# A change to a kernel

A Trainium2 kernel in raw Bass. Each change is traced through the code before it is run; then its result is given, and at the end why.

## The inputs

From the reference program:

~~~python
kernel_name = 'mk_vit_tower_d2_tok_img256_r4_8f6474'
~~~

The reference program's inputs, by name, type and shape:

~~~text
x: float32 [128, 1, 64, 1000]
L0_tok_weight: float32 [1600, 64]
L0_tok_bias: float32 [64]
L0_attn_Wq: float32 [64, 64]
L0_attn_Wk: float32 [64, 64]
L0_attn_Wv: float32 [64, 64]
L0_attn_Wo: float32 [64, 64]
L0_ffn_router_w1: float32 [64, 32]
L0_ffn_router_b1: float32 [32]
L0_ffn_router_w2: float32 [32, 6]
L0_ffn_router_b2: float32 [6]
L0_ffn_expert_w1: float32 [6, 64, 64]
L0_ffn_expert_b1: float32 [6, 64]
L0_ffn_expert_w2: float32 [6, 64, 64]
L0_ffn_expert_b2: float32 [6, 64]
L0_ffn_expert_w3: float32 [6, 64, 64]
L0_ffn_expert_b3: float32 [6, 64]
L1_attn_Wq_comp: float32 [64, 64]
L1_attn_Wkv_comp: float32 [64, 64]
L1_attn_Wqc: float32 [64, 48]
L1_attn_Wqr: float32 [64, 16]
L1_attn_Wkc: float32 [64, 48]
L1_attn_Wkr: float32 [64, 16]
L1_attn_Wv: float32 [64, 64]
L1_ffn_router_w: float32 [8, 64]
L1_ffn_w1: float32 [8, 64, 64]
L1_ffn_b1: float32 [8, 64]
L1_ffn_w2: float32 [8, 64, 64]
L1_ffn_b2: float32 [8, 64]
~~~

## The kernel

This version passes the check below. Parts that the changes do not touch are left out, as marked.

~~~python
from contextlib import ExitStack
import concourse.bass as bass
import numpy as np
from concourse import mybir
F32 = mybir.dt.float32
F32R = mybir.dt.float32r
BF16 = mybir.dt.bfloat16
ALU = mybir.AluOpType
ACT = mybir.ActivationFunctionType
AX_X = mybir.AxisListType.X
B = 128
R = 64
T = 1000
PW, SW = 25, 12
L = (T - PW) // SW + 1
D = 64
G = 8
NG = B // G
NPAIR = G // 2
HALF = NPAIR * L
E0, E1 = 6, 8
EP = 8
RH = 32
ROPE0 = 48
EPS = 1e-5
BIG = 1e30
CP = 32
# ... lines 28 to 34 stand in the diff
def constants():
    l = np.arange(L)
    count = np.maximum(l, 1).astype(np.float32)
    relu_mask = (l[:, None] <= l[None, :]).astype(np.float32) / count[None, :]
    causal_bias = np.where(l[None, :] <= l[:, None], 0.0, -BIG).astype(np.float32)
    half = (D - ROPE0) // 2
    theta = (np.float32(1.0) / np.power(np.float32(10000.0), np.arange(half, dtype=np.float32) / np.float32(half))).astype(np.float32)
    angle = (np.arange(L, dtype=np.float32)[:, None] * theta[None, :]).astype(np.float32)
    cos, sin = np.cos(angle).astype(np.float32), np.sin(angle).astype(np.float32)
    rope_c, rope_s = np.ones((2, D, L), np.float32), np.zeros((2, D, L), np.float32)
    for i in range(half):
        rope_c[:, ROPE0 + 2 * i] = rope_c[:, ROPE0 + 2 * i + 1] = cos[:, i]
        rope_s[:, ROPE0 + 2 * i] = -sin[:, i]
        rope_s[:, ROPE0 + 2 * i + 1] = sin[:, i]
    out = {
        "c_ident": np.eye(128, dtype=np.float32),
        "c_relu_mask": relu_mask,
        "c_causal_bias": causal_bias,
        "c_rope_c": rope_c.reshape(2 * D, L),
        "c_rope_s": rope_s.reshape(2 * D, L),
    }
    for tag, E in (("0", E0), ("1", E1)):
        sel = np.zeros((2, 2, CP, E // 2, 2, D), np.float32)
        part = np.zeros((3, CP, 3), np.float32)
        for i in range(3):
            part[i, :, i] = 1.0
# ... lines 61 to 63 left out
        out["c_part" + tag] = part.reshape(NR, 3)
        out["c_first" + tag] = np.tile((E - np.arange(E)).astype(np.float32), (L, 1))
    return out
def in_groups(step, first=0):
    for g in range(first, NG):
        step(g)
def exists(g):
    return 0 <= g < NG
# ... lines 72 to 74 left out
class Chain:
    def __init__(self, eng, sem):
        self.eng, self.sem, self.k = eng, sem, 0
    def mark(self, ins):
        ins.then_inc(self.sem, 1)
# ... lines 80 to 83 left out
    def __call__(self, ins):
        self.mark(ins)
# ... lines 86 to 88 left out
def slots(t, g):
    return t[:, g * G:g * G + G, :]
def slot(t, g, b):
    return t[:, g * G + b, :]
def column(t, g, b):
    return t[:, g * G + b:g * G + b + 1]
def build(nc, A, out):
    with ExitStack() as ctx:
        def sb(name, shape, dt=F32):
            return ctx.enter_context(nc.sbuf_tensor(name, shape, dt))
        psum = ctx.enter_context(nc.psum_tensor("bank", [128, 8, 512], F32))
        banks = [psum[:, i, :] for i in range(8)]
        h = sb("h", [L, B, D])
        stats = sb("stats", [L, B, 6])
        mean = sb("mean", [L, B])
        rstd = sb("rstd", [L, B])
        tmp = sb("tmp", [L, 3, B])
        centred = sb("centred", [L, G, D])
        ident = sb("ident", [128, 128])
        ident16 = sb("ident16", [128, 128], BF16)
        def sem(name):
            return ctx.enter_context(nc.semaphore(name))
# ... lines 111 to 119 stand in the diff
        stage_rope_attention(nc, banks, h, stats, ident, attn[1], norm[2], norm[3], Z)
        stage_moe(nc, psum, h, stats, ident, ident16, 1, moe[1], norm[3], None, Z, out)
def zeroed_tiles(sb, sem):
    Z = Tiles()
    Z.z = [sb(f"z{p}", [128, NPAIR, 2, L]) for p in (0, 1)]
    Z.v = [sb(f"v{p}", [128, NPAIR * 2 * D]) for p in range(4)]
    Z.pt = [sb(f"pt{p}", [128, G, L]) for p in (0, 1)]
    Z.cp = sb("cp", [L, 2 * G, 3, CP], BF16)
    Z.ct = [sb(f"ct{p}", [128, G, L], BF16) for p in (0, 1)]
# ... lines 129 to 171 stand in the diff
                    W.clear(pool)
                for f in range(AHEAD):
                    following.normalise(pool, f)
            @block.scalar
            def _(act):
                for s in (0, 1):
                    act.dma_start(weight[s * R:(s + 1) * R, :, :], w).then_inc(weights, 16)
                for s in (0, 1):
# ... lines 180 to 195 stand in the diff
                def turn(u):
                    if u == 0:
                        pe.wait_ge(consts, 3 * 16)
                    if u >= 1:
                        pe.wait_ge(stored, u)
                    for s in (0, 1):
                        pe.wait_ge(activated, 2 * u + 1 + s)
# ... lines 203 to 229 stand in the diff
                    if u in MULTIPLY_IN:
                        k = MULTIPLY_IN.index(u)
                        for i in (0, 1):
                            attn[i].multiply(pe, k, banks[6 + i])
# ... lines 234 to 266 stand in the diff
                        k = MULTIPLY_IN.index(u)
                        for i in (0, 1):
                            attn[i].place(dve, k, banks[6 + i])
                    if u in PREPARE_IN:
# ... lines 271 to 277 stand in the diff
        self.h, self.stats, self.mean, self.rstd, self.tmp, self.centred = shared
        self.xn = xn
        self.delay = delay
        self.own, self.varied = sem(name + "_own"), sem(name + "_varied")
        self.rooted, self.scaled = sem(name + "_rooted"), sem(name + "_scaled")
        self.shifted, self.normed = sem(name + "_shifted"), sem(name + "_normed")
        self.k = 0
    def link(self, dve, ins):
        self.k += 1
        ins.then_inc(self.own, 1)
        dve.wait_ge(self.own, self.k)
    def vary(self, dve, half):
        cols = slice(half * B // 2, (half + 1) * B // 2)
        even, odd = self.stats[:, cols, 1], self.stats[:, cols, 4]
        var, d, q = (self.tmp[:, i, cols] for i in range(3))
        n = D // 2
        self.link(dve, dve.tensor_tensor(d, even, odd, ALU.subtract))
        self.link(dve, dve.scalar_tensor_tensor(var, d, float(n * n) / D / D, d, ALU.mult, ALU.mult))
        self.link(dve, dve.tensor_tensor(q, self.stats[:, cols, 2], self.stats[:, cols, 5], ALU.add))
        self.link(dve, dve.scalar_tensor_tensor(var, q, 1.0 / D, var, ALU.mult, ALU.add))
        dve.tensor_scalar(var, var, EPS, None, ALU.add).then_inc(self.varied, 1)
        self.link(dve, dve.tensor_tensor(d, even, odd, ALU.add))
        self.link(dve, dve.tensor_scalar(self.mean[:, cols], d, 0.5, None, ALU.mult))
    def root(self, act, half):
        cols = slice(half * B // 2, (half + 1) * B // 2)
        act.wait_ge(self.varied, half + 1)
        act.activation(self.rstd[:, cols], self.tmp[:, 0, cols], ACT.Sqrt).then_inc(self.rooted, 1)
    def invert(self, dve, half):
        cols = slice(half * B // 2, (half + 1) * B // 2)
        var, d, q = (self.tmp[:, i, cols] for i in range(3))
        rstd = self.rstd[:, cols]
# ... lines 309 to 311 left out
        self.link(dve, dve.tensor_tensor(q, d, d, ALU.mult))
        self.link(dve, dve.tensor_tensor(q, q, var, ALU.mult))
        self.link(dve, dve.tensor_scalar(q, q, -0.5, 1.5, ALU.mult, ALU.add))
        dve.tensor_tensor(rstd, d, q, ALU.mult).then_inc(self.scaled, 1)
    def rows(self, g):
        return self.xn[g % 3][:].rearrange("p (b d) -> p b d", d=D)
    def normalise(self, pool, g):
        pool.wait_ge(self.scaled, 2 if g >= NG // 2 else 1)
        wait(pool, self.normed, g)
        mean, rstd = (t[:, G * g:G * g + G].unsqueeze(2) for t in (self.mean, self.rstd))
        pool.tensor_tensor(self.centred[:], slots(self.h, g), mean.broadcast_to([L, G, D]), ALU.subtract).then_inc(self.shifted, 1)
        pool.wait_ge(self.shifted, g + 1)
        pool.tensor_tensor(self.rows(g), self.centred[:], rstd.broadcast_to([L, G, D]), ALU.mult).then_inc(self.normed, 1)
    @staticmethod
    def after_dve(dve, g, mine, following):
        if mine is not None and g == 0:
            for b in range(G):
                ins = dve.bn_stats(slot(mine.stats, NG - 1, b), slot(mine.h, NG - 1, b))
            mine.link(dve, ins)
# ... lines 331 to 334 left out
        if following is not None and g == 10:
            if mine is not None:
                dve.wait_ge(mine.normed, NG // 2)
            following.vary(dve, 0)
        if following is not None and g == 12:
            following.invert(dve, 0)
    @staticmethod
    def after_act(act, g, mine, following):
        if mine is not None and g == 1 + mine.delay:
            mine.root(act, 1)
        if following is not None and g == 11:
            following.root(act, 0)
def relu_weights(nc, A, sb, sem, ident):
# ... lines 348 to 353 left out
    loaded, cleared, in_bank, placed = sem("ra_loaded"), sem("ra_cleared"), sem("ra_in_bank"), sem("ra_placed")
# ... lines 355 to 357 left out
    def load(eng):
        for i, n in enumerate(("L0_attn_Wq", "L0_attn_Wk", "L0_attn_Wv", "L0_attn_Wo")):
            eng.dma_start(raw[:, i, :], A[n]).then_inc(loaded, 16)
        eng.dma_start(W.mask[:], A["c_relu_mask"]).then_inc(loaded, 16)
    def multiply(pe, k, bank):
        if k == 0:
            pe.wait_ge(loaded, 5 * 16)
            for s in (0, 1):
                pe.matmul(bank[s * D:(s + 1) * D, s * D:(s + 1) * D], raw[:, 0, :], raw[:, 1, :], start=True, stop=True)
            pe.transpose(bank[0:D, 3 * D:4 * D], raw[:, 3, :], ident[0:D, 0:D]).then_inc(in_bank, 1)
# ... lines 368 to 380 left out
    W.clear, W.load, W.multiply, W.place = clear, load, multiply, place
    return W
def rope_weights(nc, A, sb, sem, ident):
# ... lines 384 to 389 left out
    W.bias = sb("sa_bias", [L, L])
    loaded, cleared, in_bank, placed = sem("sa_loaded"), sem("sa_cleared"), sem("sa_in_bank"), sem("sa_placed")
    def clear(pool):
        pool.memset(W.w[:], 0.0).then_inc(cleared, 1)
    def load(eng):
        for i, n in enumerate(("L1_attn_Wq_comp", "L1_attn_Wkv_comp")):
            eng.dma_start(comp[:, i, :], A[n]).then_inc(loaded, 16)
        for i, n in enumerate(("L1_attn_Wqc", "L1_attn_Wkc")):
            eng.dma_start(heads[:, i, 0:ROPE0], A[n]).then_inc(loaded, 16)
        for i, n in enumerate(("L1_attn_Wqr", "L1_attn_Wkr")):
            eng.dma_start(heads[:, i, ROPE0:D], A[n]).then_inc(loaded, 16)
        eng.dma_start(heads[:, 2, :], A["L1_attn_Wv"]).then_inc(loaded, 16)
        eng.dma_start(W.rope[:, 0, :], A["c_rope_c"]).then_inc(loaded, 16)
        eng.dma_start(W.rope[:, 1, :], A["c_rope_s"]).then_inc(loaded, 16)
        eng.dma_start(W.bias[:], A["c_causal_bias"]).then_inc(loaded, 16)
    def multiply(pe, k, bank):
        if k == 0:
            pe.wait_ge(loaded, 10 * 16)
            for i in (0, 1):
                mm = pe.transpose(bank[0:D, D * i:D * i + D], comp[:, i, :], ident[0:D, 0:D])
# ... lines 410 to 416 left out
    def place(dve, k, bank):
# ... lines 418 to 422 left out
        for s in (0, 1):
            rows, cols = slice(s * D, (s + 1) * D), slice(s * D, (s + 1) * D)
            for i, at in ((0, 0), (1, 1), (2, 4)):
                dve.tensor_copy(W.w[rows, at, cols], bank[rows, D * i:D * i + D])
# ... lines 427 to 429 left out
    W.clear, W.load, W.multiply, W.place = clear, load, multiply, place
    return W
def stage_relu_attention(nc, banks, h, stats, ident, W, mine, following, Z):
    with ExitStack() as ctx:
        def sb(name, shape, dt=F32):
            return ctx.enter_context(nc.sbuf_tensor(name, shape, dt))
        def sem(name):
            return ctx.enter_context(nc.semaphore("ra_" + name))
        xt = [sb(f"ra_xt{p}", [128, HALF]) for p in (0, 1)]
        x_bank, q_bank, v_bank, s_bank, o_bank = banks[0], banks[1], banks[2], banks[3:5], banks[5:7]
# ... lines 440 to 450 left out
        added = sem("added")
        with nc.Block() as block:
            @block.gpsimd
            def _(pool):
# ... lines 455 to 457 left out
                def step(f):
                    wait(pool, x_turned, f - 2)
                    mine.normalise(pool, f)
                in_groups(step, AHEAD)
# ... lines 462 to 468 left out
                for f in range(AHEAD):
                    following.normalise(pool, f)
            @block.scalar
            def _(act):
                def copy_x(g):
                    act.wait_ge(x_turned, g + 1)
                    act.activation(xt[g % 2][:], x_bank[:, 0:HALF], ACT.Copy).then_inc(x_ready, 1)
                def copy_qv(g):
# ... lines 477 to 480 left out
                    for s in (0, 1):
                        rows = slice(s * D, (s + 1) * D)
                        act.activation(qz[g % 2][rows, :, s, :], q_bank[rows, 0:HALF].rearrange("p (j l) -> p j l", l=L), ACT.Copy).then_inc(q_ready, 1)
# ... lines 484 to 487 left out
                    act.activation(v[g % 3][0:L, :], v_bank[0:L, :], ACT.Copy).then_inc(v_ready, 1)
# ... lines 489 to 491 left out
                def step(g):
                    if exists(g + 2):
                        copy_x(g + 2)
                    if exists(g + 1):
                        copy_qv(g + 1)
                    LayerNorm.after_act(act, g, mine, following)
                in_groups(step)
            @block.tensor
            def _(pe):
                def turn(g):
                    pe.wait_ge(normed, g + 1)
                    wait(pe, x_ready, g)
                    for j in range(NPAIR):
                        mm = pe.transpose(x_bank[:, L * j:L * j + L], mine.rows(g)[:, 2 * j:2 * j + 2, :], ident[0:L, 0:L])
                    mm.then_inc(x_turned, 1)
                def project(g):
                    pe.wait_ge(x_ready, g + 1)
                    wait(pe, q_ready, 2 * g)
                    pe.matmul(q_bank[:, 0:HALF], W.qk[:], xt[g % 2][:], start=True, stop=True).then_inc(q_done, 1)
                    wait(pe, v_ready, g)
                    for j in range(NPAIR):
                        mm = pe.matmul(v_bank[0:L, 128 * j:128 * j + 128], xt[g % 2][:, L * j:L * j + L], W.vo[:], start=True, stop=True)
                    mm.then_inc(v_done, 1)
                def mix(g):
                    pe.wait_ge(v_ready, g + 1)
                    pe.wait_ge(weighed, 2 * g + 2)
                    wait(pe, added, g - 1)
# ... lines 519 to 524 left out
                def step(g):
                    pe.wait_ge(q_ready, 2 * g + 2)
                    for c in (0, 1):
                        wait(pe, weighed, 2 * g - 1 + c)
                        for j in (2 * c, 2 * c + 1):
                            mm = pe.matmul(s_bank[c][0:L, (j % 2) * 2 * L:(j % 2 + 1) * 2 * L], xt[g % 2][:, L * j:L * j + L],
                                           qz[g % 2][:, j, :, :], start=True, stop=True)
                        mm.then_inc(scored, 1)
                    if exists(g + 2):
                        turn(g + 2)
                    if exists(g + 1):
                        project(g + 1)
                    if exists(g - 1):
                        mix(g - 1)
                in_groups(step)
                mix(NG - 1)
            @block.vector
            def _(dve):
# ... lines 543 to 545 left out
                def add(g):
                    dve.wait_ge(mixed, g + 1)
                    dve.tensor_tensor(slots(h, g), o_bank[g % 2][0:L, :].rearrange("p (b d) -> p b d", d=D), slots(h, g), ALU.add).then_inc(added, 1)
                def statistics(g):
                    dve.wait_ge(added, g + 1)
                    for b in range(G):
                        dve.bn_stats(slot(stats, g, b), slot(h, g, b))
                def step(g):
                    for c in (0, 1):
                        dve.wait_ge(scored, 2 * g + 1 + c)
                        wait(dve, mixed, g - 1)
                        dve.scalar_tensor_tensor(
                            pt[g % 2][0:L, NPAIR * c:NPAIR * c + NPAIR, :], s_bank[c][0:L, 0:HALF].rearrange("p (b l) -> p b l", l=L), 0.0,
                            W.mask[:].unsqueeze(1).broadcast_to([L, NPAIR, L]), ALU.max, ALU.mult).then_inc(weighed, 1)
                    if exists(g - 2):
                        statistics(g - 2)
                    if exists(g - 1):
                        add(g - 1)
                    LayerNorm.after_dve(dve, g, mine, following)
# ... lines 565 to 567 left out
def stage_rope_attention(nc, banks, h, stats, ident, W, mine, following, Z):
    with ExitStack() as ctx:
        def sb(name, shape, dt=F32):
            return ctx.enter_context(nc.sbuf_tensor(name, shape, dt))
        def sem(name):
            return ctx.enter_context(nc.semaphore("sa_" + name))
        w, rope, bias = W.w, W.rope, W.bias
# ... lines 575 to 608 left out
        shared = sem("shared")
        scaled = sem("scaled")
        added = sem("added")
        SCALE = float(D) ** -0.5
        with nc.Block() as block:
            @block.gpsimd
            def _(pool):
# ... lines 616 to 619 left out
                def rotate(g):
# ... lines 621 to 625 left out
                    pool.tensor_tensor(q[p][:], turn_c[:, 0], turn_s[:, 0], ALU.add).then_inc(rotated, 1)
                    pool.wait_ge(rotated, 3 * g + 1)
                    for s in (0, 1):
                        ins = pool.tensor_tensor(kz[p][s * D:(s + 1) * D, :, s, :], turn_c[s * D:(s + 1) * D, 1],
                                                 turn_s[s * D:(s + 1) * D, 1], ALU.add)
                        ins.then_inc(rotated, 1)
                def step(g):
                    rotate(g)
                    if exists(g + 3):
                        normal(g + 3)
                    else:
                        f = g + 3 - NG
                        pool.wait_ge(rotated, 3 * g + 3)
                        following.normalise(pool, f)
                        pool.wait_ge(following.normed, f + 1)
                in_groups(step)
            @block.scalar
            def _(act):
                def copy_x(g):
                    act.wait_ge(x_turned, g + 1)
                    act.activation(xt[g % 2][:], xo_bank[:, 0:HALF], ACT.Copy).then_inc(x_ready, 1)
                def copy_v(g):
                    act.wait_ge(v_done, g + 1)
                    wait(act, mixed, g - 3)
                    act.activation(v[g % 4][0:L, :], v_bank[0:L, :], ACT.Copy).then_inc(v_ready, 1)
                def copy_p(g):
                    act.wait_ge(p_turned, g + 1)
                    wait(act, mixed, g - 1)
                    for c in (0, 1):
                        act.activation(pt[g % 2][0:L, NPAIR * c:NPAIR * c + NPAIR, :], p_bank[c][0:L, 0:HALF].rearrange("p (b l) -> p b l", l=L),
                                       ACT.Copy).then_inc(p_ready, 1)
                def raise_(g):
                    act.wait_ge(shifted, g + 1)
                    wait(act, p_turned, g - 1)
                    wait(act, shared, g - 1)
# ... lines 661 to 669 left out
                def step(g):
                    if exists(g - 1):
                        copy_p(g - 1)
                    if exists(g + 3):
                        copy_x(g + 3)
                    raise_(g)
                    if exists(g + 2):
                        copy_v(g + 2)
                    LayerNorm.after_act(act, g, mine, following)
# ... lines 679 to 681 left out
            def _(pe):
# ... lines 683 to 735 left out
                def step(g):
                    if exists(g + 1):
                        score(g)
                    if exists(g - 1):
                        turn_p(g - 1)
                    if g == NG - 2:
                        score(NG - 1)
                    if exists(g + 3):
                        turn(g + 3)
                    if exists(g + 2):
                        project(g + 2)
                    if exists(g - 1):
                        mix(g - 1)
                    if exists(g + 2):
                        project_v(g + 2)
# ... lines 751 to 754 left out
            def _(dve):
                def rope_parts(g):
                    dve.wait_ge(qk_done, g + 1)
                    wait(dve, rotated, 3 * g)
                    for i in (0, 1):
                        ins = dve.tensor_tensor(turn_c[:, i], qk_bank[i][:, 0:HALF].rearrange("p (j l) -> p j l", l=L),
                                                rope[:, 0, :].unsqueeze(1).broadcast_to([128, NPAIR, L]), ALU.mult)
                    ins.then_inc(cos_done, 1)
                    dve.wait_ge(sw_done, g + 1)
                    for i in (0, 1):
                        ins = dve.tensor_tensor(turn_s[:, i], sw_bank[i][:, 0:HALF].rearrange("p (j l) -> p j l", l=L),
                                                rope[:, 1, :].unsqueeze(1).broadcast_to([128, NPAIR, L]), ALU.mult)
                    ins.then_inc(sin_done, 1)
                def mask(g):
                    for c in (0, 1):
                        dve.wait_ge(scored, 2 * g + 1 + c)
                        dve.tensor_tensor(masked[g % 2][:, NPAIR * c:NPAIR * c + NPAIR, :], s_bank[c][0:L, 0:HALF].rearrange("p (b l) -> p b l", l=L),
                                          bias[:].unsqueeze(1).broadcast_to([L, NPAIR, L]), ALU.add).then_inc(biased, 1)
# ... lines 773 to 775 left out
                    dve.tensor_scalar(low[g % 2][:], top[:], -SCALE, None, ALU.mult).then_inc(shifted, 1)
                def add(g):
                    dve.wait_ge(raised, G * g + G)
                    dve.reciprocal(share[:], total[g % 2][:]).then_inc(shared, 1)
                    dve.wait_ge(shared, g + 1)
                    dve.wait_ge(mixed, g + 1)
                    dve.tensor_tensor(mixed_sb[:], xo_bank[0:L, :].rearrange("p (b d) -> p b d", d=D),
                                      share[:].unsqueeze(2).broadcast_to([L, G, D]), ALU.mult).then_inc(scaled, 1)
                    dve.wait_ge(scaled, g + 1)
                    dve.tensor_tensor(slots(h, g), mixed_sb[:], slots(h, g), ALU.add).then_inc(added, 1)
                def statistics(g):
                    dve.wait_ge(added, g + 1)
# ... lines 788 to 791 left out
                def step(g):
                    if exists(g + 1):
                        mask(g)
                    if g == NG - 2:
                        mask(NG - 1)
                    if exists(g + 2):
                        rope_parts(g + 2)
                    if exists(g - 2):
                        statistics(g - 2)
                    if exists(g - 1):
                        add(g - 1)
                    LayerNorm.after_dve(dve, g, mine, following)
# ... lines 804 to 806 left out
def moe_weights(nc, A, sb, sem, layer):
    last = layer == 1
    E = E1 if last else E0
# ... lines 810 to 821 left out
    W.part = sb(tag + "part", [NR, 3])
    W.sel_raw = sb(tag + "sel_raw", [128, NP * 128])
    W.sel = sb(tag + "sel", [128, NP * 128], BF16)
    W.first = sb(tag + "first", [L, E])
# ... lines 826 to 830 left out
    W.loaded, W.cleared, W.prepared = sem(tag + "loaded"), sem(tag + "cleared"), sem(tag + "prepared")
# ... lines 832 to 837 left out
    def load(eng):
        def get(dst, src):
            W.n_loads += 1
            eng.dma_start(dst, src).then_inc(W.loaded, 16)
        w_in, b_in = A["L1_ffn_w1" if last else "L0_ffn_expert_w1"], A["L1_ffn_b1" if last else "L0_ffn_expert_b1"]
        w_out, b_out = A["L1_ffn_w2" if last else "L0_ffn_expert_w3"], A["L1_ffn_b2" if last else "L0_ffn_expert_b3"]
        eng.wait_ge(W.cleared, len(zeroed))
        with nc.allow_non_contiguous_dma(reason="small biases"):
            for s in (0, 1):
                get(W.w1[s * D:(s + 1) * D, :, :], w_in.rearrange("e d h -> d e h"))
                get(W.b1[s * D:(s + 1) * D, :], b_in.rearrange("(k e) h -> e h k", e=2)[s])
                get(W.wo[s * D:(s + 1) * D, :, :], w_out.rearrange("(k e) h d -> e h k d", e=2)[s])
            for r in range(3):
                for i in range(3):
                    get(W.bo_raw[r * CP + i * EP:r * CP + i * EP + E, :], b_out)
            get(W.part[:], A[f"c_part{layer}"])
            get(W.sel_raw[:], A[f"c_sel{layer}"])
            get(W.first[:], A[f"c_first{layer}"])
            for s in (0, 1):
                if last:
                    get(W.wr[s * D:(s + 1) * D, s * EP:s * EP + E], A["L1_ffn_router_w"].rearrange("e d -> d e"))
                else:
                    get(W.wr[s * D:(s + 1) * D, s * RH:(s + 1) * RH], A["L0_ffn_router_w1"])
                    get(W.b2[s * D:(s + 1) * D, :], A["L0_ffn_expert_b2"].rearrange("(k e) h -> e h k", e=2)[s])
                    get(W.br1[s * RH:(s + 1) * RH, :], A["L0_ffn_router_b1"].rearrange("(r a) -> r a", a=1))
                    get(W.wr2[s * RH:(s + 1) * RH, s * EP:s * EP + E], A["L0_ffn_router_w2"])
                    get(W.wr2[2 * RH:2 * RH + 1, s * EP:s * EP + E], A["L0_ffn_router_b2"].rearrange("(a e) -> a e", a=1))
            if not last:
                for e in range(E):
                    s = e % 2
                    get(W.w2[s * D:(s + 1) * D, e // 2, s * D:(s + 1) * D], A["L0_ffn_expert_w2"][e])
    def prepare(dve):
        done = 0
        def link(ins):
            nonlocal done
            done += 1
            ins.then_inc(W.prepared, 1)
            dve.wait_ge(W.prepared, done)
        dve.wait_ge(W.loaded, W.n_loads * 16)
        link(dve.tensor_copy(W.sel[:], W.sel_raw[:]))
        for j in range(3):
            src = W.bo_raw if j == 0 else W.bo_rest
# ... lines 880 to 887 left out
    W.clear, W.load, W.prepare = clear, load, prepare
    return W
def stage_moe(nc, psum, h, stats, ident, ident16, layer, W, mine, following, Z, out):
    last = layer == 1
    E = E1 if last else E0
# ... lines 893 to 901 left out
    with ExitStack() as ctx:
        def sb(name, shape, dt=F32):
            return ctx.enter_context(nc.sbuf_tensor(f"m{layer}_{name}", shape, dt))
        def sem(name):
            return ctx.enter_context(nc.semaphore(f"m{layer}_{name}"))
# ... lines 907 to 945 left out
        added = sem("added")
        chain = sem("chain")
        sent = [sem(f"sent{p}") for p in (0, 1)] if last else None
        with nc.Block() as block:
            @block.sync
            def _(sp):
                if last:
                    dst = out.rearrange("b l d -> l b d")
                    def step(g):
                        sp.wait_ge(added, g + 1)
                        sp.dma_start(dst[:, G * g:G * g + G, :], fin[g % 2][:]).then_inc(sent[g % 2], 16)
                    in_groups(step)
                    for p in (0, 1):
                        sp.wait_ge(sent[p], NG // 2 * 16)
            @block.gpsimd
            def _(pool):
                def step(f):
                    wait(pool, x_turned, f - 2)
                    mine.normalise(pool, f)
# ... lines 965 to 970 left out
            def _(act):
                def copy_x(f):
# ... lines 973 to 977 left out
                    act.activation(xt[f % len(xt)][:], front[:, 0:HALF], ACT.Copy).then_inc(x_ready, 1)
                def router_hidden(f):
                    act.wait_ge(r_done, f + 1)
                    wait(act, routed, f)
                    act.activation(rh[0:2 * RH, :], front[0:2 * RH, 0:HALF], ACT.Relu, bias=W.br1[:]).then_inc(r_ready, 1)
# ... lines 983 to 991 left out
                def combine(g):
                    act.wait_ge(c_turned, g + 1)
                    wait(act, o_done, g - 1)
                    act.activation(ct[g % 2][0:NR, :, :], back[0:NR, 0:G * L // 2].bitcast(BF16).rearrange("p (b l) -> p b l", l=L),
                                   ACT.Copy).then_inc(c_ready, 1)
                def hidden1(g, k):
# ... lines 998 to 1000 left out
                    act.activation(h1[n % RING][:], h1_bank, ACT.Gelu if last else ACT.Relu, bias=W.b1[:, k:k + 1]).then_inc(h1_ready, 1)
                def hidden2(g, k):
# ... lines 1003 to 1005 left out
                    act.activation(h2[n % RING][:], h2_bank, ACT.Relu, bias=W.b2[:, k:k + 1]).then_inc(h2_ready, 1)
                def output(g):
                    act.wait_ge(o_done, g + 1)
                    wait(act, o_turned, g)
                    act.activation(osb[:], o_bank[:, 0:HALF], ACT.Copy).then_inc(o_ready, 1)
# ... lines 1011 to 1022 left out
                def step(g):
                    f = g + FRONT
                    for k in range(NP):
                        if k < LAST:
                            hidden1(g, k + 1)
                        elif exists(g + 1):
                            hidden1(g + 1, 0)
                        if k == 0 and exists(f) and not last:
                            copy_x(f)
                        if not last:
                            hidden2(g, k)
                            if k == 0 and exists(f):
                                router_hidden(f)
                            if k == 0 and exists(g - 1):
                                output(g - 1)
                            if (g % 2, k) == (0, 2) and exists(g + 2):
                                exponents(g // 2 + 1)
                        if (g % 2, k) == SECOND and exists(g + 1):
                            weight_of_second(g // 2 + 1)
                        if k == COMBINE and exists(g + 1):
                            combine(g + 1)
                        if k == COMBINE and exists(f + 1) and last:
                            copy_x(f + 1)
                    LayerNorm.after_act(act, g, mine, following)
# ... lines 1047 to 1050 left out
            def _(pe):
# ... lines 1052 to 1060 left out
                def router(f):
                    pe.wait_ge(x_ready, f + 1)
                    pe.matmul(front[0:2 * RH, 0:HALF], W.wr[:], xt[f % len(xt)][:], start=True, stop=True).then_inc(r_done, 1)
# ... lines 1064 to 1072 left out
                def turn_combine(g):
                    pe.wait_ge(cp_ready, g // 2 + 1)
                    if g >= 2:
                        pe.wait_ge(added, g - 1)
# ... lines 1077 to 1115 left out
                def sum_pair(g, k):
# ... lines 1117 to 1119 left out
                    for s in (0, 1):
                        cols = slice(s * D, (s + 1) * D)
# ... lines 1122 to 1128 left out
                def finish_sum(g):
                    for s in (0, 1):
                        cols = slice(s * D, (s + 1) * D)
# ... lines 1132 to 1138 left out
                def turn_output(g):
# ... lines 1140 to 1144 left out
                    if g == NG - 1:
                        pe.wait_ge(added, g)
# ... lines 1147 to 1215 left out
            def _(dve):
# ... lines 1217 to 1220 left out
                def take_logits(f):
# ... lines 1222 to 1228 left out
                    dve.tensor_tensor(here, bank, wide(top[:, f % 2, :], G), ALU.subtract).then_inc(lg_read, 1)
                def route(n, k):
                    src = lg[n % 2] if last else ev
# ... lines 1232 to 1245 left out
                    if k == 1:
# ... lines 1247 to 1250 left out
                        ins = dve.tensor_reduce(second, rest[:], AX_X, ALU.max)
                        if last:
                            ins.then_inc(exp_in, 1)
                            dve.wait_ge(exp_in, n + 1)
                        else:
                            ch(ins)
                            dve.scalar_tensor_tensor(small[:, 3, :], second, -1.0, small[:, 6, :], ALU.add, ALU.mult).then_inc(exp_in, 1)
# ... lines 1258 to 1275 left out
                    if k >= 5:
                        i = k - 5
                        wait(dve, c_turned, 2 * n)
                        at = slice(i * EP, i * EP + E)
                        ins = dve.tensor_copy(cp[:, :, :, at], (cw if i == 0 else rest)[:].unsqueeze(2).broadcast_to([L, 2 * G, 3, E]))
                        if i == 2:
                            ins.then_inc(cp_ready, 1)
# ... lines 1283 to 1285 left out
                def weigh(g, k):
# ... lines 1287 to 1290 left out
                    src = h1 if last else h2
                    dve.tensor_tensor(hm[k][:], cb_bank, src[n % RING][:], ALU.mult).then_inc(hm_ready, 1)
                def output(g):
                    dve.wait_ge(o_done, g + 1)
                    wait(dve, o_turned, g)
                    dve.tensor_tensor(osb[:], o_banks[0], xt[g % len(xt)][:], ALU.add).then_inc(o_even, 1)
                    dve.wait_ge(o_even, g + 1)
                    dve.tensor_tensor(osb[:], o_banks[1], osb[:], ALU.add).then_inc(o_ready, 1)
                def residual(g):
# ... lines 1300 to 1302 left out
                    dst = fin[g % 2][:] if last else slots(h, g)
# ... lines 1304 to 1315 left out
                def step(g):
                    f = g + FRONT
                    n = g // 2 + 1
                    for k in range(NP):
                        if k == 1:
                            if last and exists(g - 1):
                                output(g - 1)
                            if exists(f):
                                take_logits(f)
                        if k == 2 and exists(g - 1):
                            residual(g - 1)
                        if exists(2 * n):
                            for r in ROUTE.get((g % 2, k), ()):
                                route(n, r)
                        if not last and g % 2 == 0 and k < 2 and exists(g - 3 + k):
                            statistics(g - 3 + k)
                        if not last and g == NG - 1 and k == 0:
                            statistics(g - 2)
                        weigh(g, k)
                    LayerNorm.after_dve(dve, g, mine, following)
# ... lines 1336 to 1348 left out
def kernel(**inputs):
# ... lines 1350 to 1352 left out
    arrays, A = {}, {}
    for name in _INS:
        a = np.ascontiguousarray(inputs[name])
        arrays[f"in_{name}_dram"] = a
        A[name] = nc.dram_tensor(f"in_{name}_dram", a.shape, mybir.dt.from_np(a.dtype), kind="ExternalInput").ap()
    for name, a in constants().items():
        arrays[f"{name}_dram"] = np.ascontiguousarray(a)
        A[name] = nc.dram_tensor(f"{name}_dram", a.shape, mybir.dt.from_np(a.dtype), kind="ExternalInput").ap()
# ... lines 1361 to 1364 left out
~~~

## The check

Each version is built for the chip and then run in the instruction-level simulator with its race detector on. The run must end, and the outputs must be finite and agree with the reference within bounds. A version can fail by a data race, a semaphore race, a deadlock, NaN or inf, wrong values, a read of memory that it has not written, or a refusal by the build. The simulator fills memory that was never written with NaN and refuses most reads of bytes that still belong to an earlier tile.

## Change 1, to the kernel above

~~~diff
--- before.py
+++ after.py
@@ -28,7 +28,8 @@
 NR = 3 * CP
 UNIT = 16
 NU = B // UNIT
-NBLOCK = L + (PW - 1) // SW
+HP = L // 2
+SLOTS = 5
 LOAD_IN, MULTIPLY_IN, PREPARE_IN = {0: (0, 1), 1: (2,), 2: (3,)}, (2, 3), (4, 5)
 RING = 3
 AHEAD = 3
@@ -111,9 +112,15 @@
         attn = [relu_weights(nc, A, sb, sem, ident), rope_weights(nc, A, sb, sem, ident)]
         moe = [moe_weights(nc, A, sb, sem, layer) for layer in (0, 1)]
         shared = (h, stats, mean, rstd, tmp, centred)
-        xn = [[sb(f"xn{i}{p}", [L, G * D]) for p in range(3)] for i in (0, 1)]
-        norm = [LayerNorm(sem, f"ln{i}", shared, xn[i % 2], i == 1) for i in range(4)]
-        stage_patches(nc, A, banks, h, stats, ident, ident16, attn, moe, norm[0])
+        def layer_norm(i, xn):
+            return LayerNorm(sem, f"ln{i}", shared, xn, i == 1)
+        def normalised(i):
+            return [sb(f"xn{i}{p}", [L, G * D]) for p in range(3)]
+        xn = [normalised(0)]
+        norm = [layer_norm(0, xn[0])]
+        stage_patches(nc, A, psum, banks, h, stats, ident, ident16, attn, moe, norm[0])
+        xn.append(normalised(1))
+        norm += [layer_norm(i, xn[i % 2]) for i in (1, 2, 3)]
         Z = zeroed_tiles(sb, sem)
         stage_relu_attention(nc, banks, h, stats, ident, attn[0], norm[0], norm[1], Z)
         stage_moe(nc, psum, h, stats, ident, ident16, 0, moe[0], norm[1], norm[2], Z, None)
@@ -129,43 +136,53 @@
     Z.rh = sb("rh", [2 * RH + 1, HALF])
     Z.pool_cleared, Z.dve_cleared = sem("z_pool_cleared"), sem("z_dve_cleared")
     return Z
-def stage_patches(nc, A, banks, h, stats, ident, ident16, attn, moe, following):
+def stage_patches(nc, A, psum, banks, h, stats, ident, ident16, attn, moe, following):
     with ExitStack() as ctx:
         def sb(name, shape, dt=F32):
             return ctx.enter_context(nc.sbuf_tensor(name, shape, dt))
         def sem(name):
             return ctx.enter_context(nc.semaphore(name))
         x = A["x"].rearrange("(k s) o r t -> (s o r) k t", s=2)
-        image = [sb(f"image{p}", [128, NPAIR, T]) for p in range(3)]
-        cols = [sb(f"cols{p}", [128, SW, UNIT // 2, NBLOCK]) for p in (0, 1)]
+        image = [sb(f"image{p}", [128, 2, T]) for p in range(SLOTS)]
+        fore = [sb(f"fore{p}", [128, SW, UNIT // 2, HP]) for p in (0, 1)]
+        mid = [sb(f"mid{p}", [128, SW, UNIT // 2, HP]) for p in (0, 1)]
+        aft = sb("aft", [128, SW, UNIT // 2, HP])
+        ends = [sb(f"ends{p}", [128, 2, UNIT // 2, HP]) for p in (0, 1)]
         weight = sb("tok_weight", [128, PW, D])
+        w_sum = sb("tok_weight_sum", [128, SW, D])
         bias = sb("tok_bias", [128, 1])
+        both = sb("tok_both", [128, 2, NPAIR * HP])
         fm = [[sb(f"tok_fm{p}{s}", [128, HALF]) for s in (0, 1)] for p in (0, 1)]
-        loaded = [[sem(f"image_loaded{p}{q}") for q in (0, 1)] for p in range(3)]
+        loaded = [sem(f"image_loaded{p}") for p in range(SLOTS)]
         weights, consts = sem("weights_loaded"), sem("consts_loaded")
-        parted = sem("image_parted")
+        copied, parted, behind = sem("image_copied"), sem("image_parted"), sem("image_behind")
+        weighted = sem("weights_summed")
         summed = sem("patches_summed")
+        shared = sem("patches_shared")
+        added = sem("patches_added")
         activated = sem("patches_activated")
         turned = sem("patches_turned")
         stored = sem("patches_stored")
         own = sem("patches_own")
-        sum_bank = [banks[0:2], banks[2:4]]
         turn_bank = banks[4:6]
         w = A["L0_tok_weight"].rearrange("(r c) d -> r c d", c=PW)
         b1 = A["L0_tok_bias"].rearrange("(d a) -> d a", a=1)
+        def blocks(pairs, n):
+            first = (0, 0, SW, 2 * SW - 8)[n]
+            at = n * SW - first
+            return pairs[:, :, first:first + 2 * SW * HP].rearrange("p k (m c) -> p c k m", c=2 * SW)[:, at:at + (SW if n < 3 else 1)]
+        def sums(u):
+            return psum[:, 2 * (u % 2):2 * (u % 2) + 2, 0:3 * HALF // 2]
+        def parts(u, s):
+            return sums(u)[:, s, :].rearrange("p (a m) -> p a m", a=3)[:, 0:3:2, :]
         with nc.Block() as block:
             @block.sync
             def _(sp):
-                def load(g):
-                    for q in (0, 1):
-                        sp.dma_start(image[g % 3][:, 2 * q:2 * q + 2, :], x[:, NPAIR * g + 2 * q:NPAIR * g + 2 * q + 2, :]).then_inc(loaded[g % 3][q], 16)
-                for g in range(3):
-                    load(g)
-                def step(g):
-                    if exists(g + 3):
-                        sp.wait_ge(parted, 2 * g + 2)
-                        load(g + 3)
-                in_groups(step)
+                for i in range(4 * NU):
+                    if i >= SLOTS:
+                        sp.wait_ge(behind, i - SLOTS + 1)
+                        sp.wait_ge(copied, i - SLOTS + 1)
+                    sp.dma_start(image[i % SLOTS][:], x[:, 2 * i:2 * i + 2, :]).then_inc(loaded[i % SLOTS], 16)
             @block.gpsimd
             def _(pool):
                 for W in (*attn, *moe):
@@ -180,16 +197,41 @@
                     act.dma_start(bias[s * D:(s + 1) * D, :], b1).then_inc(consts, 16)
                 act.dma_start(ident[:], A["c_ident"]).then_inc(consts, 16)
                 act.wait_ge(consts, 3 * 16)
+                def store(u):
+                    act.wait_ge(turned, u + 1)
+                    for s in (0, 1):
+                        ins = act.activation(h[:, UNIT * u + s:UNIT * u + UNIT:2, :], turn_bank[s][0:L, :].rearrange("p (b d) -> p b d", d=D), ACT.Copy)
+                    ins.then_inc(stored, 1)
+                def copy(u, q):
+                    i, k = 4 * u + q, 2 * q
+                    act.wait_ge(loaded[i % SLOTS], i // SLOTS * 16 + 16)
+                    if u >= 2:
+                        act.wait_ge(summed, u - 1)
+                    src = image[i % SLOTS][:]
+                    act.activation(mid[u % 2][:, :, k:k + 2, :], blocks(src, 1), ACT.Copy)
+                    for a in (0, 1):
+                        ins = act.activation(ends[u % 2][:, a, k:k + 2, :], blocks(src, 2 + a)[:, 0], ACT.Copy)
+                    ins.then_inc(copied, 1)
+                for q in range(4):
+                    copy(0, q)
                 for u in range(NU):
+                    if u + 1 < NU:
+                        for q in range(4):
+                            copy(u + 1, q)
                     act.wait_ge(summed, u + 1)
-                    if u >= 2:
-                        act.wait_ge(turned, u - 1)
+                    if u >= 1:
+                        act.wait_ge(added, 2 * u)
+                    act.activation(both[:], sums(u)[:, :, HALF // 2:HALF], ACT.Copy).then_inc(shared, 1)
+                    if u >= 1:
+                        store(u - 1)
                     for s in (0, 1):
-                        act.activation(fm[u % 2][s][:], sum_bank[u % 2][s][:, 0:HALF], ACT.Gelu, bias=bias[:]).then_inc(activated, 1)
+                        act.wait_ge(added, 2 * u + 1 + s)
+                        act.activation(fm[u % 2][s][:], fm[u % 2][s][:], ACT.Gelu, bias=bias[:]).then_inc(activated, 1)
                     for W in LOAD_IN.get(u, ()):
                         (*attn, *moe)[W].load(act)
                     for g in (2 * u, 2 * u + 1):
                         LayerNorm.after_act(act, g, None, following)
+                store(NU - 1)
             @block.tensor
             def _(pe):
                 pe.wait_ge(weights, 2 * 16)
@@ -203,27 +245,31 @@
                         for j in range(NPAIR):
                             mm = pe.transpose(turn_bank[s][0:L, 128 * j:128 * j + 128], fm[u % 2][s][:, L * j:L * j + L], ident[:])
                     mm.then_inc(turned, 1)
-                def window(u, c, s, t, j0, j1):
-                    m = c // SW
-                    return pe.matmul(sum_bank[u % 2][s][t * D:(t + 1) * D, L * j0:L * j1], weight[s * R:(s + 1) * R, c, :],
-                                     cols[u % 2][s * R:(s + 1) * R, c % SW, 2 * j0 + t:2 * j1:2, m:m + L],
-                                     start=(c == 0), stop=(c == PW - 1))
+                def products(u, at, weights, tile, n, more):
+                    for c in range(n):
+                        for s in (0, 1):
+                            for t in (0, 1):
+                                pe.matmul(sums(u)[t * D:(t + 1) * D, s, HALF // 2 * at:HALF // 2 * (at + 1)], weights[s * R:(s + 1) * R, c, :],
+                                          tile[s * R:(s + 1) * R, c, t:UNIT // 2:2, :], start=(c == 0), stop=(c == n - 1 and not more))
+                def last_column(u, at, a):
+                    for s in (0, 1):
+                        for t in (0, 1):
+                            mm = pe.matmul(sums(u)[t * D:(t + 1) * D, s, HALF // 2 * at:HALF // 2 * (at + 1)], weight[s * R:(s + 1) * R, PW - 1, :],
+                                           ends[u % 2][s * R:(s + 1) * R, a, t:UNIT // 2:2, :], start=False, stop=True)
+                    return mm
                 for u in range(NU):
+                    if u >= 2:
+                        pe.wait_ge(added, 2 * u - 2)
                     if u == 0:
-                        for j in (0, 2):
-                            pe.wait_ge(parted, j + 2)
-                            for c in range(PW):
-                                for s in (0, 1):
-                                    for t in (0, 1):
-                                        mm = window(u, c, s, t, j, j + 2)
-                    else:
-                        pe.wait_ge(parted, 4 * u + 4)
-                        if u >= 2:
-                            pe.wait_ge(activated, 2 * u - 2)
-                        for c in range(PW):
-                            for s in (0, 1):
-                                for t in (0, 1):
-                                    mm = window(u, c, s, t, 0, NPAIR)
+                        pe.wait_ge(weighted, 2)
+                    pe.wait_ge(copied, 4 * u + 4)
+                    products(u, 1, w_sum, mid[u % 2], SW, False)
+                    pe.wait_ge(parted, 4 * u + 4)
+                    products(u, 0, weight[:, 0:SW, :], fore[u % 2], SW, True)
+                    last_column(u, 0, 0)
+                    pe.wait_ge(behind, 4 * u + 4)
+                    products(u, 2, weight[:, SW:2 * SW, :], aft, SW, True)
+                    mm = last_column(u, 2, 1)
                     mm.then_inc(summed, 1)
                     if u >= 1:
                         turn(u - 1)
@@ -234,33 +280,49 @@
                 turn(NU - 1)
             @block.vector
             def _(dve):
-                def part(g, q):
-                    u, k = g // 2, NPAIR * (g % 2) + 2 * q
-                    dve.wait_ge(loaded[g % 3][q], g // 3 * 16 + 16)
+                def part(u, q):
+                    i, k = 4 * u + q, 2 * q
+                    dve.wait_ge(loaded[i % SLOTS], i // SLOTS * 16 + 16)
                     if u >= 2:
                         dve.wait_ge(summed, u - 1)
-                    src, dst = image[g % 3][:, 2 * q:2 * q + 2, :], cols[u % 2][:, :, k:k + 2, :]
-                    dve.tensor_copy(dst[:, :, :, 0:NBLOCK - 1], src[:, :, 0:(NBLOCK - 1) * SW].rearrange("p k (m c) -> p c k m", c=SW))
-                    dve.tensor_copy(dst[:, 0, :, NBLOCK - 1:NBLOCK], src[:, :, (NBLOCK - 1) * SW:(NBLOCK - 1) * SW + 1]).then_inc(parted, 1)
-                def store(u):
-                    dve.wait_ge(turned, u + 1)
+                    src = image[i % SLOTS][:]
+                    dve.tensor_tensor(fore[u % 2][:, :, k:k + 2, :], blocks(src, 0), blocks(src, 1), ALU.subtract).then_inc(parted, 1)
+                def part_behind(u, q):
+                    i, k = 4 * u + q, 2 * q
+                    if u >= 1:
+                        dve.wait_ge(summed, u)
+                    src = image[i % SLOTS][:]
+                    dve.tensor_tensor(aft[:, :, k:k + 2, :], blocks(src, 1), blocks(src, 2), ALU.subtract).then_inc(behind, 1)
+                def add(u):
+                    dve.wait_ge(shared, u + 1)
+                    if u >= 2:
+                        dve.wait_ge(turned, u - 1)
                     for s in (0, 1):
-                        ins = dve.tensor_copy(h[:, UNIT * u + s:UNIT * u + UNIT:2, :], turn_bank[s][0:L, :].rearrange("p (b d) -> p b d", d=D))
-                    ins.then_inc(stored, 1)
+                        dve.tensor_tensor(fm[u % 2][s][:].rearrange("p (m a) -> p a m", a=2), parts(u, s),
+                                          both[:, s, :].unsqueeze(1).broadcast_to([128, 2, NPAIR * HP]), ALU.add).then_inc(added, 1)
                 def statistics(g):
                     dve.wait_ge(stored, g // 2 + 1)
                     for b in range(G):
                         dve.bn_stats(slot(stats, g, b), slot(h, g, b))
-                for i in range(4):
-                    part(i // 2, i % 2)
+                for q in range(4):
+                    part(0, q)
+                    part_behind(0, q)
+                    if q == 0:
+                        dve.wait_ge(weights, 2 * 16)
+                        dve.tensor_tensor(w_sum[:], weight[:, 0:SW, :], weight[:, SW:2 * SW, :], ALU.add).then_inc(weighted, 1)
+                        dve.wait_ge(weighted, 1)
+                        dve.tensor_scalar(weight[:, SW:2 * SW, :], weight[:, SW:2 * SW, :], -1.0, None, ALU.mult).then_inc(weighted, 1)
                 dve.wait_ge(consts, 3 * 16)
                 dve.tensor_copy(ident16[:], ident[:]).then_inc(own, 1)
                 for u in range(NU):
                     if u + 1 < NU:
-                        for i in range(4):
-                            part(2 * u + 2 + i // 2, i % 2)
+                        for q in range(4):
+                            part(u + 1, q)
+                    if u + 1 < NU:
+                        for q in range(4):
+                            part_behind(u + 1, q)
+                    add(u)
                     if u >= 1:
-                        store(u - 1)
                         statistics(2 * u - 2)
                         statistics(2 * u - 1)
                     if u in MULTIPLY_IN:
@@ -271,7 +333,6 @@
                         moe[PREPARE_IN.index(u)].prepare(dve)
                     for g in (2 * u, 2 * u + 1):
                         LayerNorm.after_dve(dve, g, None, following)
-                store(NU - 1)
                 statistics(NG - 2)
 class LayerNorm:
     def __init__(self, sem, name, shared, xn, delay):
~~~

### Trace

1. Hunks in order.
   - Constants: `NBLOCK` goes; `HP = 41` and `SLOTS = 5` come.
   - `build`: `xn1*` and `norm[1..3]` are created after `stage_patches`, which now also takes `psum`.
   - `stage_patches` tiles: five `image` slots of two pairs; `fore`, `mid`, `aft`, `ends`, `w_sum`, `both`; semaphores `copied`, `behind`, `weighted`, `shared`, `added`; views `blocks`, `sums`, `parts`.
   - SP: 32 loads through 5 slots. ACT: gains `copy`, the `both` copy and `store`; Gelu runs in place.
   - PE: three products of 12 columns plus `last_column`. DVE: subtractions, the weight sum and negation, `add`.

2. Arithmetic. L = 975//12+1 = 82, HALF = 328, HALF//2 = 164. For even l=2m the result is W0·X0 + W1·X1 + w24·X2[0]. The code forms (W0+W1)X1 from `mid`, plus W0(X0−X1) from `fore`, plus the last column on `ends[0]`. The sum is right. For odd l it adds −W1(X1−X2), which turns W0X1+W1X1 into W0X1+W1X2, plus w24·X3[0] from `ends[1]`. Also right. Column 24 lies outside the negated range `SW:2*SW` = 12:24.

3. Does `blocks` stay inside 1000 samples? Starts 0, 0, 12, 16 with length 24·41 = 984 end at 984, 984, 996, 1000. Offsets are 0, 12, 12, 20. For n=3, 16+20 = 36 = 3·12, and m=40 reads sample 996. Shapes are [128,12,2,41], and [128,2,41] after `[:, 0]`. Destinations match, each with three free dimensions. Every byte of all eight k positions is written by q=0..3 (k=0,2,4,6), so no NaN fill is read.

4. Layout of `fm`. The product's moving tile `t:UNIT//2:2` gives 4×41 = 164 columns ordered (j,m). `"p (m a) -> p a m"` writes element 2(41j+m)+a = 82j+(2m+a), which is the L·j+l that `turn` transposes. `parts` picks a=0 and a=2 of three 164-column areas, [128,2,164], matching `both` broadcast. `store` writes samples 16u+s step 2, as before.

5. PSUM. 492 fp32 columns fit one 512-column bank. Could `start=True` of one area break another? The Trainium skill's PSUM page says the first-matmul flag clears written bits for the whole bank and written quadrants, not data. Each bank and t half runs area 1 to completion, then area 0 including `last_column`, then area 2. No group is open when another starts; `start=False` in `last_column` finds its own bits set. s chooses both row half and bank, so different row tiles write different banks; t chooses quadrants. The interleaving is harmless.

6. Operand legality. `both` is read by ACT over two banks with a 512-element step in a free dimension, which addresses the next bank of the same partition; reading several banks in one instruction is allowed on TRN2. `add` takes one PSUM and one SBUF operand on DVE. The two-input subtractions start at partition 0 on both sides. All tiles are fp32, and matmul operands share partition ranges.

7. Image slots. Load i waits for `behind` and `copied` ≥ i−4, so load 5 needs 1 and load 9 needs 5. Is `part`'s read covered, having no term in SP's wait? `part(u,q)` precedes `part_behind(u,q)` on DVE's strict FIFO, and the later instruction cannot start until the earlier drains; its increment covers both. ACT's three copies likewise form a FIFO with the count on the last. Each slot has its own `loaded`, and a slot never has two loads outstanding.

8. Tile reuse. `fore` at u=2 waits `summed` ≥1, after PE's unit 0. `mid` and `ends` have the same wait on ACT. Single `aft` at u=1 waits `summed` ≥1, after all unit 0 products. `both` at u waits `added` ≥2u, so both reads of u−1 are done. `fm[u%2]` at u=2 waits `turned` ≥1. Sums banks at u=2 wait `added` ≥2, which follows ACT's read through `shared`.

9. Deadlock, first trips. DVE finishes unit 0 parts, behinds, `weighted` 2. ACT copies 0..3. PE then makes `summed` 1 without needing anything else. DVE's `part(1)` needs loads 4..7, requiring counts up to 3: available. `part_behind(1)` needs `summed` 1; `add(0)` needs `shared` 1, for which ACT first does `copy(1)`, whose loads are the same. ACT then waits `added` 1 and 2, supplied by `add(0)`.

10. Middle trip, u=2. DVE `part(3)` needs loads 12..15, so counts up to 11; unit 2 has supplied 12. `copy(3)` on ACT waits `summed` 2. PE unit 2 waits `added` 2 and counts 12, then `summed` 3 and `turn(1)`, needing `activated` 4 and `stored` 1. ACT reached `store(0)` at u=1, before waiting for `added` 3. ACT's `store(1)` needs `turned` 2, which needs no later DVE `add`. No cycle.

11. Last trip, u=7. No parts remain; `add(7)` waits `shared` 8 and `turned` 6. PE's final `turn(7)` needs `stored` 7, given by ACT's `store(6)` in the same trip. ACT then runs `store(7)`, and DVE's `statistics(14)` waits `stored` 8. Group 15 is still taken in the next stage.

12. Weights. `w_sum` is written from both halves after `weights` 32; `weighted` 1 is awaited before the in-place negation; PE waits `weighted` 2. Moving `h` writes to ACT: `statistics` waits `stored`, and the pool's `normalise` follows through `scaled`.

13. Space. New stage tiles: 40000+31488+31488+15744+5248+6400+3072+4+1312+5248 = 140004 bytes, against 124164 before; deferring `xn1` returns 6144. Shared tiles including `xn0` come to 47360, total 187364. Weight tiles are partly unprinted; printed shapes suggest about 22 KB, giving about 209.7 KB against about 212,800 bytes. Tight, and the exact sum cannot be formed because allocations are left out.

14. Late `xn1` and norms: their first use is in `following.normalise` of the next stage, and `norm[0]` alone is used earlier. `Z` was already allocated over released stage memory at this point, so `xn1` adds the same kind of reuse after the block ends.

15. Weighing: no ordering or value fault was found. The riskiest new access is the single `aft`, closed by `dve.wait_ge(summed, u)`; the residual risk is space. A pass is forecast.

Verdict before the run: it passes the check (chance of passing: 82 in 100).

### Result

The version passed the check. It also gave the right result on a Trainium2 chip.

## Why change 1 passed

A near version deadlocked:

~~~text
DeadlockException: Deadlock detected!
simulate(): machine quiescent with 58 timeline(s) still parked — deadlock:
  core 0 I-160: parked on SemWait { wait: SyncWait { sync_type: semaphore, id: 117, ant_name: Some("ln0_scaled"), wait_mode: sem_ge_imm, wait_value: Some(1), wait_reg: None }, receive_overhead_ns: 35 }
  core 0 I-1892: parked on SemWait { wait: SyncWait { sync_type: semaphore, id: 136, ant_name: Some("patches_stored"), wait_mode: sem_ge_imm, wait_value: Some(1), wait_reg: None }, receive_overhead_ns: 7 }
[cut]
~~~

From that version to this one:

~~~diff
--- before.py
+++ after.py
@@ -223,9 +223,9 @@
                         act.wait_ge(added, 2 * u)
                     act.activation(both[:], sums(u)[:, :, HALF // 2:HALF], ACT.Copy).then_inc(shared, 1)
+                    if u >= 1:
+                        store(u - 1)
                     for s in (0, 1):
                         act.wait_ge(added, 2 * u + 1 + s)
                         act.activation(fm[u % 2][s][:], fm[u % 2][s][:], ACT.Gelu, bias=bias[:]).then_inc(activated, 1)
-                    if u >= 1:
-                        store(u - 1)
                     for W in LOAD_IN.get(u, ()):
                         (*attn, *moe)[W].load(act)
@@ -319,11 +319,11 @@
                         for q in range(4):
                             part(u + 1, q)
-                    if u >= 1:
-                        statistics(2 * u - 2)
-                        statistics(2 * u - 1)
                     if u + 1 < NU:
                         for q in range(4):
                             part_behind(u + 1, q)
                     add(u)
+                    if u >= 1:
+                        statistics(2 * u - 2)
+                        statistics(2 * u - 1)
                     if u in MULTIPLY_IN:
                         k = MULTIPLY_IN.index(u)
~~~

The easiest place to break is the ring between ACT and DVE around `stored`. DVE's `statistics(2 * u - 2)` waits for `stored`. ACT's `store(u - 1)` gives it, and ACT's in-place Gelu waits for `added`, which DVE gives.

In the near version ACT at u=1 waited `added` 3 before `store(0)`. DVE at u=1 ran `statistics(0)`, waiting `stored` 1, before `add(1)`, which raises `added` to 3. Each engine issues in order, so neither could go on.

The message fits. I-1892 is parked on `patches_stored` at 1, likely DVE's `statistics(0)`: PE would stop earlier, at `behind` 12, because `part_behind(2)` stood behind the statistics. I-160 on `ln0_scaled` at 1 is likely the pool's `normalise`, held downstream. ACT's wait is in the cut part.

Here `store(u - 1)` stands before `act.wait_ge(added, 2 * u + 1 + s)`, needing only `turned` 1 at u=1, and the statistics follow `add(u)`. By the code, either move alone would open this ring (not run). The rule comes from the code: a wait cannot be met by an increment that sits behind it in a cycle of queues. The version also passed on the chip.

The trace in hindsight. Step 10 decided it: "ACT reached `store(0)` at u=1, before waiting for `added` 3", which is the order the near version lacked. It did not follow the other half, `statistics` after `add(u)`, and step 15 ranked `aft` as riskiest.

Step 7 is false in "the later instruction cannot start until the earlier drains". The Trainium skill's VectorE page says a next op that is not held starts earlier; strict FIFO order is what its PSUM page supports.

Step 13's "about 22 KB" of weight tiles was a guess over left-out lines; the pass settles that the space fits. The other recounted numbers hold.

Three slips changed nothing. Step 3's "each with three free dimensions" is false for the `ends` slices, which have two. Step 6's "`both` is read by ACT" should name `sums(u)`, which ACT reads into `both`. Step 14's first use in `following.normalise` holds for `xn1`, but a late norm is first used in `following.vary`: `norm[1]` in the same next stage, `norm[2]` and `norm[3]` in later ones.

To carry over. When work that waits on another engine's increment moves between two engines' queues, list both queues in order for the first steady trip and check that no wait stands ahead of the increment that the other engine needs to supply it.
